# A change to a kernel

A Trainium2 kernel in raw Bass for eight cores. Each change is traced through the code before it is run; then its result is given, and at the end why.

## The inputs

From the reference program:

~~~python
kernel_name = 'mk_hybrid_d1_jaxref_r8_ad1b65'
~~~

The reference program's inputs, by name, type and shape, before any split over the cores:

~~~text
L0_attn_a_x: float32 [4, 1024, 128]
L0_attn_a_w_qkv: float32 [384, 128]
L0_attn_a_b_qkv: float32 [384]
L0_attn_a_w_o: float32 [128, 128]
L0_attn_a_b_o: float32 [128]
L0_attn_b_Wq: float32 [128, 128]
L0_attn_b_bq: float32 [128]
L0_attn_b_Wk: float32 [128, 128]
L0_attn_b_bk: float32 [128]
L0_attn_b_Wv: float32 [128, 128]
L0_attn_b_bv: float32 [128]
L0_attn_b_Wo: float32 [128, 128]
L0_attn_b_bo: float32 [128]
L0_ffn_Wg: float32 [8, 128]
L0_ffn_W1: float32 [8, 352, 128]
L0_ffn_W2: float32 [8, 352, 128]
L0_ffn_W3: float32 [8, 128, 352]
~~~

## The kernel

This version passes the check below. Parts that the changes do not touch are left out, as marked.

~~~python
from contextlib import ExitStack
import concourse.bass as bass
from concourse import mybir
F32 = mybir.dt.float32
F32R = mybir.dt.float32r
I32 = mybir.dt.int32
U32 = mybir.dt.uint32
ALU = mybir.AluOpType
ACT = mybir.ActivationFunctionType
AX_X = mybir.AxisListType.X
CORES = 8
P = 128
B, N, D = 4, 1024, 128
SHARE = CORES // B
OWN = N // SHARE
TILES, OWN_TILES = N // P, OWN // P
E, HID, TOP = 8, 352, 2
# ... lines 18 to 21 left out
CT = 4
CHUNK = CT * P
HID_PARTS = -(-HID // P)
HID_PAD = HID_PARTS * P
# ... lines 26 to 29 left out
MAX_SLOTS = slots(TILES)
EVEN_SLOTS = MAX_SLOTS + MAX_SLOTS % 2
HID_RING = 3
GH = 4
GROUPS = NB // GH
STRIP = P // GH
# ... lines 36 to 38 left out
SCALE = float(DB) ** -0.5
# ... lines 40 to 42 left out
    def sb(self, name, shape, dt=F32):
        return self.ctx.enter_context(self.nc.sbuf_tensor(name, shape, dt))
    def sem(self, name):
        return self.ctx.enter_context(self.nc.semaphore(name))
# ... lines 47 to 56 left out
    for count in shape:
        n *= count
    return n
class Pack:
# ... lines 61 to 63 left out
    def __getitem__(self, name):
        at = 0
# ... lines 66 to 75 left out
class Steps:
    def __init__(self, eng, sem):
        self.eng, self.sem, self.n = eng, sem, 0
    def did(self, ins):
        ins.then_inc(self.sem, 1)
        self.n += 1
        return self.n
    def wait(self, n):
        self.eng.wait_ge(self.sem, n)
# ... lines 85 to 87 left out
    def sb(self, name, shape, dt=F32):
        return self.ctx.enter_context(self.nc.sbuf_tensor(f"{self.tag}_{name}", shape, dt))
    def psum(self, name, shape):
        return self.ctx.enter_context(self.nc.psum_tensor(f"{self.tag}_{name}", shape, F32))
    def sem(self, name):
        return self.c.sem(f"{self.tag}_{name}")
def keep_warm(nc, dst, src, count):
    for _ in range(count):
        nc.tensor.matmul(dst, src[:, 0:P], src, start=True, stop=True)
class Norm:
    def __init__(self, nc, c, tag, tiles, by_pool=False):
# ... lines 99 to 111 left out
    def variances(self, own, tiles):
        nc = self.nc
        own.wait(own.n)
        for t in tiles:
            done = own.did(nc.vector.bn_aggr(self.moments[:, t, :], self.stats[:, t, :]))
        own.wait(done)
        at = slice(tiles[0], tiles[-1] + 1)
        nc.vector.tensor_scalar(self.std[:, at], self.moments[:, at, 1], EPS, None, ALU.add).then_inc(self.var_ready, 1)
    def root_by_pool(self, pool, tiles, count):
        at = slice(tiles[0], tiles[-1] + 1)
        pool.wait_ge(self.var_ready, count)
        self.nc.gpsimd.tensor_tensor(self.std[:, at], self.std[:, at], self.c.minus_half[:, at], ALU.pow).then_inc(self.std_ready, 1)
    def root(self, act, tiles, count):
        at = slice(tiles[0], tiles[-1] + 1)
        act.wait_ge(self.var_ready, count)
        self.nc.scalar.activation(self.std[:, at], self.std[:, at], ACT.Sqrt).then_inc(self.std_ready, 1)
    def invert(self, dve, own, tiles, count):
        at = slice(tiles[0], tiles[-1] + 1)
        dve.wait_ge(self.std_ready, count)
        if self.by_pool:
            return
        own.wait(own.did(self.nc.vector.reciprocal(self.std[:, at], self.std[:, at])))
    def invert_for_scalar(self, dve, own, tiles, count, ready):
        at = slice(tiles[0], tiles[-1] + 1)
        self.invert(dve, own, tiles, count)
        self.nc.vector.scalar_tensor_tensor(out=self.shift[:, at], in0=self.moments[:, at, 0], scalar=-1.0, in1=self.std[:, at],
                                            op0=ALU.mult, op1=ALU.mult).then_inc(ready, 1)
    def apply_by_scalar(self, dst, t):
        return self.nc.scalar.activation(dst, self.c.x[:, t, :], ACT.Identity, bias=self.shift[:, t:t + 1],
                                         scale=self.std[:, t:t + 1])
# ... lines 142 to 144 left out
class Padded:
# ... lines 146 to 148 left out
        def sb(name, shape, dt=F32):
            return ctx.enter_context(nc.sbuf_tensor(name, shape, dt))
        self.k_pad = [[sb(f"k_pad{u}_{h}", [P, N], F32R) for h in range(GH)] for u in range(2)]
        self.v_all = sb("v_all", [P, TILES, NB, STRIP])
        self.hid = [sb(f"hid{u}", [P, HID_PAD]) for u in range(HID_RING)]
    def zero(self, done):
        for hid in self.hid:
            self.nc.gpsimd.memset(hid[:, HID:], 0.0).then_inc(done, 1)
        for pads in self.k_pad:
            for pad in pads:
                self.nc.gpsimd.memset(pad[:].bitcast(F32), 0.0).then_inc(done, 1)
        half = TILES // 2
        for a in (0, half):
            self.nc.gpsimd.memset(self.v_all[:, a:a + half], 0.0).then_inc(done, 1)
def attention_a(nc, c, io, padded, norm, next_norm):
    HALVES = ((0, CT), (CT, TILES))
    with ExitStack() as ctx:
# ... lines 166 to 170 left out
        xnt = s.sb("xnt", [P, N])
# ... lines 172 to 176 left out
        warm = s.sb("warm", [P, CHUNK])
# ... lines 178 to 181 left out
        p_y = [s.psum(f"p_y{u}", [P, CT, D]) for u in range(2)]
        x_in = [s.sem(f"x_in{u}") for u in range(2)]
        first_here = s.sem("first_here")
# ... lines 185 to 201 left out
        later_in = s.sem("later_in")
# ... lines 203 to 207 left out
        def _(sp):
            sp.dma_start(c.x[:, 0:CT, :], io["x"][:, 0:CT, :]).then_inc(x_in[0], 16)
            sp.dma_start(first_in.all[:], io["pack_first"]).then_inc(first_here, 16)
            sp.dma_start(c.x[:, CT:, :], io["x"][:, CT:, :]).then_inc(x_in[1], 16)
            sp.dma_start(fold_in.all[:], io["pack_fold"]).then_inc(fold_here, 16)
            sp.dma_start(c.pack_r.all[:], io["pack_r"]).then_inc(later_in, 16)
            for e in range(0, E, E // 4):
                at = slice(e, e + E // 4)
                sp.dma_start(c.w_in[:, at], io["w_in"][:, at]).then_inc(later_in, 16)
            for e in range(0, E, E // 2):
# ... lines 218 to 224 stand in the diff
            padded.zero(zeroed)
        @block.scalar
        def _(act):
            act.wait_ge(warmed, 1)
            nc.scalar.activation(rooted[:], warm[:, 0:1], ACT.Sqrt)
            for u, (lo, hi) in enumerate(HALVES):
                norm.root(act, range(lo, hi), u + 1)
            for u, (lo, hi) in enumerate(HALVES):
                act.wait_ge(xt_ready, u + 1)
                nc.scalar.activation(xnt[:, lo * P:hi * P], p_t[u][:], ACT.Copy).then_inc(xnt_ready, 1)
            act.wait_ge(vkwo_ready, 1)
            nc.scalar.activation(vk_wo[:], p_fold[:, 1], ACT.Copy).then_inc(vkwo_copied, 1)
            act.wait_ge(fold_ready, 1)
            nc.scalar.activation(fold[:], p_fold[:, 2], ACT.Copy).then_inc(fold_copied, 1)
# ... lines 239 to 242 left out
            next_norm.root(act, range(CT, TILES), 2)
        @block.vector
        def _(dve):
            own = Steps(dve, own_step)
            nc.vector.memset(warm[:], 1.0).then_inc(warmed, 1)
            for u, (lo, hi) in enumerate(HALVES):
                dve.wait_ge(x_in[u], 16)
                norm.statistics(own, range(lo, hi))
            for u, (lo, hi) in enumerate(HALVES):
                norm.invert(dve, own, range(lo, hi), u + 1)
                for t in range(lo, hi):
                    last = norm.apply(xn[:, t, :], t)
                last.then_inc(xn_ready, 1)
            dve.wait_ge(first_here, 16)
            for n in range(TILES):
# ... lines 258 to 260 left out
                nc.vector.tensor_tensor(kv[n % 4][:], p_kv[n % 2][:, 0:2 * D], bkv, ALU.add).then_inc(kv_copied, 1)
            dve.wait_ge(fold_here, 16)
            dve.wait_ge(vk_ready, TILES)
            nc.vector.tensor_tensor(vk[:], p_fold[:, 0], mask, ALU.mult).then_inc(vk_masked, 1)
            dve.wait_ge(fold_copied, 1)
            nc.vector.tensor_tensor(bias[:], p_fold[:, 3], bo, ALU.add).then_inc(biased, 1)
# ... lines 267 to 270 left out
            for u, (lo, hi) in enumerate(HALVES):
                dve.wait_ge(y_ready, u + 1)
                own.wait(own.n)
                nc.vector.tensor_tensor(c.x[:, lo:hi, :], c.x[:, lo:hi, :], p_y[u][:], ALU.add).then_inc(x_done, 1)
# ... lines 275 to 279 left out
        def _(pe):
            def vk_of(n):
                pe.wait_ge(kv_copied, n + 1)
                nc.tensor.matmul(p_fold[:, 0], kv[n % 4][:, D:2 * D], kv[n % 4][:, 0:D],
                                 start=n == 0, stop=n == TILES - 1).then_inc(vk_ready, 1)
            pe.wait_ge(warmed, 1)
            keep_warm(nc, p_y[0][:].rearrange("p t d -> p (t d)"), warm[:], WARM_FIRST)
            pe.wait_ge(first_here, 16)
            for u, (lo, hi) in enumerate(HALVES):
                pe.wait_ge(xn_ready, u + 1)
                for t in range(lo, hi):
                    last = nc.tensor.transpose(p_t[u][:, (t - lo) * P:(t - lo + 1) * P], xn[:, t, :], c.ident)
                last.then_inc(xt_ready, 1)
            for n in range(TILES):
# ... lines 294 to 296 left out
                nc.tensor.matmul(p_kv[n % 2][:, 0:2 * D], xnt[:, n * P:(n + 1) * P], wkv,
# ... lines 298 to 300 left out
            vk_of(TILES - 1)
# ... lines 302 to 308 left out
            for u, (lo, hi) in enumerate(HALVES):
                for t in range(lo, hi):
                    last = nc.tensor.matmul(p_y[u][:, t - lo, :], xnt[:, t * P:(t + 1) * P], fold[:], start=True, stop=True)
                last.then_inc(y_ready, 1)
            keep_warm(nc, p_t[0][:], xnt[:, 0:CHUNK], WARM_LAST)
def feed_forward(nc, c, padded, tag, T, norm, next_norm=None, out=None):
    S = slots(T)
    ROWS = TOP * T * P
    HALF = T // 2
    HALVES = ((0, HALF), (HALF, T))
# ... lines 319 to 336 stand in the diff
        best_atf = s.sb("best_atf", [P, T, TOP])
        onehot = s.sb("onehot", [P, T, TOP, E])
        chosen = s.sb("chosen", [P, E, PITCH], F32R)
        running = s.sb("running", [P, E, PITCH], F32R)
        keep = s.sb("keep", [P, E, PITCH])
        before, ones = s.sb("before", [P, P], F32R), s.sb("ones", [P, P], F32R)
        padded_count = s.sb("padded_count", [P, E + 1])
        minus_round = s.sb("minus_round", [P, E + 1])
        bases = s.sb("bases", [P, E + 1])
        place_of = s.sb("place_of", [P, T, E])
        placed = s.sb("placed", [P, T, TOP, E])
        place = s.sb("place", [P, T, TOP])
        code = s.sb("code", [P, T, TOP])
        minus_low = s.sb("minus_low", [P, T, TOP])
# ... lines 351 to 357 stand in the diff
        expert = s.sb("expert", [1, S], I32)
# ... lines 359 to 370 stand in the diff
        xnt_copied = sem("xnt_copied")
        scores_ready = sem("scores_ready")
        consts_ready = sem("consts_ready")
        chosen_ready = sem("chosen_ready")
        rank_ready = sem("rank_ready")
        item_ready = sem("item_ready")
        table_ready = sem("table_ready")
        index_ready = sem("index_ready")
        expert_ready = sem("expert_ready")
        x_stored = sem("x_stored")
        gathered = [sem(f"gathered{u}") for u in range(AHEAD + 2)]
        both_ready = sem("both_ready")
        silu_done = sem("silu_done")
        mult_done = sem("mult_done")
# ... lines 385 to 393 stand in the diff
        def turns(j):
            hidden, x = 0 <= j - HID_LAG < S, 0 <= j + XT_LEAD < S
# ... lines 396 to 401 stand in the diff
            for u, (lo, hi) in enumerate(HALVES):
# ... lines 403 to 414 stand in the diff
        def _(pool):
# ... lines 416 to 424 stand in the diff
                gather(j)
# ... lines 426 to 438 stand in the diff
            nc.scalar.activation(ones[:], c.pack_r["ones"], ACT.Copy).then_inc(consts_ready, 1)
            for u, (lo, hi) in enumerate(HALVES):
                act.wait_ge(xnt_ready, u + 1)
                nc.scalar.activation(xnt[:, lo * P:hi * P], p_xnt[u][:, 0:HALF * P], ACT.Copy).then_inc(xnt_copied, 1)
            nc.scalar.activation(silu_warm[:], c.ident[:, 0:1], ACT.Silu)
            for j in STEPS:
                if 0 <= j < S:
# ... lines 446 to 454 stand in the diff
                    next_norm.root(act, range(lo, hi), u + 1)
                    if u == 0:
                        for t in range(lo, hi):
                            if t == lo:
                                act.wait_ge(next_shifted, 1)
                            next_norm.apply_by_scalar(c.xn[:, t, :], t)
        @block.vector
        def _(dve):
            own = Steps(dve, own_step)
            def then(ins):
                own.wait(own.did(ins))
            own.did(nc.vector.memset(minus_round[:], -ROUND))
            own.did(nc.vector.memset(padded_count[:, 0:1], ROUND))
            own.did(nc.vector.memset(chosen[:].bitcast(F32), 0.0))
            ones_set = own.did(nc.vector.memset(keep[:], 1.0))
            own.wait(ones_set)
            own.did(nc.vector.memset(keep[:, :, 0:1], 0.0))
            norm.invert(dve, own, range(HALF, T), 2)
            for t in range(HALF, T):
                norm.apply(c.xn[:, t, :], t).then_inc(xn_ready, 1)
            for u, (lo, hi) in enumerate(HALVES):
                score = p_score[u][:, 0:HALF * E].rearrange("p (t e) -> p t e", t=HALF)
                dve.wait_ge(scores_ready, u + 1)
                for t in range(lo, hi):
                    last = own.did(nc.vector.max(best[:, t, :], score[:, t - lo, :]))
                own.wait(last)
                for t in range(lo, hi):
                    own.did(nc.vector.max_index(best_at[:, t, :], best[:, t, :], score[:, t - lo, :]))
            own.wait(own.n)
            then(nc.vector.tensor_copy(best_atf[:], best_at[:, :, 0:TOP]))
            then(nc.vector.tensor_tensor(onehot[:], c.iota.unsqueeze(1).unsqueeze(1).broadcast_to([P, T, TOP, E]),
                                         best_atf[:].unsqueeze(3).broadcast_to([P, T, TOP, E]), ALU.is_equal))
# ... lines 487 to 492 stand in the diff
            then(nc.vector.tensor_tensor_scan(bases[:], padded_count[:], minus_round[:], 0.0, ALU.add, ALU.add))
            then(nc.vector.tensor_tensor(place_of[:], rank[:, 0:T, :], bases[:, 0:E].unsqueeze(1).broadcast_to([P, T, E]), ALU.add))
            then(nc.vector.tensor_tensor(placed[:], onehot[:], place_of[:].unsqueeze(2).broadcast_to([P, T, TOP, E]), ALU.mult))
            then(nc.vector.tensor_reduce(place[:], placed[:], axis=AX_X, op=ALU.add))
            then(nc.vector.tensor_scalar(code[:], place[:], -(P - 1) / 2.0, ROUND, ALU.add, ALU.add))
            then(nc.vector.scalar_tensor_tensor(out=minus_low[:], in0=code[:], scalar=-ROUND, in1=place[:], op0=ALU.add, op1=ALU.subtract))
            items = code[:].rearrange("p t k -> p (t k)")
            then(nc.vector.tensor_tensor(in_slot[:], c.pack_r["slot_code"][:, 0:CODES].unsqueeze(1).broadcast_to([P, ITEMS, CODES]),
                                         items.unsqueeze(2).broadcast_to([P, ITEMS, CODES]), ALU.is_equal))
            own.did(nc.vector.tensor_tensor(
                slot_value[:], in_slot[:], rows.rearrange("p t k -> p (t k)").unsqueeze(2).broadcast_to([P, ITEMS, CODES]), ALU.mult))
            own.wait(own.n)
            low = minus_low[:].rearrange("p t k -> p (t k)")
# ... lines 506 to 549 stand in the diff
                        pe.wait_ge(xn_ready, t - lo + 1)
                    last = nc.tensor.transpose(p_xnt[u][:, (t - lo) * P:(t - lo + 1) * P], c.xn[:, t, :], c.ident)
                last.then_inc(xnt_ready, 1)
            for u, (lo, hi) in enumerate(HALVES):
                pe.wait_ge(xnt_copied, u + 1)
                for t in range(lo, hi):
# ... lines 556 to 584 stand in the diff
                hidden, x = turns(j)
# ... lines 586 to 610 stand in the diff
    UNITS = GROUPS * OWN_TILES // UT
    HALF = N // 2
    PAIR = HALF // UQ
    PAIRS = TILES // PAIR
    SLOTS = GH * PAIRS
    LEAD = 7
    TWICE_AT = (1, 3, 5, 7, 9, 11)
    RING = 3
    O_COPY_AT, O_T_AT, O_AT = 2, 4, 5
    PASS_1 = {(0, i): [LEAD + i] for i in range(SLOTS - LEAD + 1)}
# ... lines 621 to 627 left out
    MAX_T_AT = [at + (1 if step == 0 else 3) for step, at in enumerate(MAX_AT)]
    ADD_MAX_AT = [at + (1 if step == 0 else 4) for step, at in enumerate(MAX_AT)]
    OUT_T_AT, OUT_COPY_AT, OUT_AT, OUT_ADD_AT = 8, 9, 11, 12
    assert UT * GH * 2 == SLOTS and RING * 2 < 8
    with ExitStack() as ctx:
        s = Stage(nc, c, ctx, tag)
        sem = s.sem
        whole = [s.sb(f"whole{u}", [P, HALF]) for u in range(2)]
        xn = c.xn
        xnt = [s.sb(f"xnt{u}", [P, HALF]) for u in range(2)]
# ... lines 638 to 640 left out
        low = [s.sb(f"low{n}", [P, HALF], F32R) for n in range(2)]
# ... lines 642 to 650 left out
        bank = [s.psum(f"bank{n}", [P, HALF]) for n in range(8)]
# ... lines 652 to 696 left out
        x_added = sem("x_added")
# ... lines 698 to 704 left out
        def late(step, slot, after=0):
# ... lines 706 to 725 left out
        def own_strip(h, half):
            at = slice(half * HALF, (half + 1) * HALF)
# ... lines 728 to 733 left out
        def _(sp):
            for g in range(1, GROUPS):
                sp.wait_ge(pool_stack_ready, len(PARTS) * g)
                if g >= 2:
                    sp.wait_ge(st_ready, (g - 1) * SLOTS * OWN_TILES // UT)
                for h in range(GH):
                    sp.dma_start(k_pad[g % 2][h][strip(h), :].bitcast(F32), k_st[g % 2][strip(h), :].bitcast(F32)).then_inc(alone_in[g], 16)
            sp.wait_ge(alone_in[GROUPS - 1], 16 * GH)
        @block.gpsimd
        def _(pool):
# ... lines 744 to 746 left out
            for n in range(FIRST, len(PROJ)):
# ... lines 748 to 755 left out
                nc.gpsimd.tensor_tensor(stack_of(n), whole[n % 2][:], low[n % 2][:].bitcast(F32),
                                        ALU.subtract).then_inc(pool_stack_ready, 1)
                if n == len(PROJ) - 1:
                    own = c.x[:, 0:OWN_TILES, :]
                    pool.wait_ge(bias_copied, 1)
                    nc.gpsimd.tensor_tensor(own, own, bias[:].unsqueeze(1).broadcast_to([P, OWN_TILES, D]),
                                            ALU.add).then_inc(biased, 1)
# ... lines 763 to 765 left out
        def _(act):
            def copy_xt(u):
                act.wait_ge(xt_ready, u + 1)
                nc.scalar.activation(xnt[u][:], bank[3 + u][:], ACT.Copy).then_inc(xnt_ready, 1)
            def alone_of(half):
                act.wait_ge(stack_ready, 2 + half)
                for h in padded.BY_SCALAR:
                    dst, src = own_strip(h, half)
                    nc.scalar.activation(dst, src, ACT.Copy).then_inc(scalar_alone, 1)
            def low_of(n):
# ... lines 776 to 782 left out
                nc.scalar.activation(low[n % 2][:], proj_bank(n)[:], ACT.Identity, bias=low_bias, scale=low_rows).then_inc(low_ready, 1)
# ... lines 784 to 787 left out
            def copy_v(u):
                act.wait_ge(v_ready, u + 1)
                act.wait_ge(ones_ready, 1)
                nc.scalar.activation(v_all[:, u * CT:(u + 1) * CT, :, 0:DB],
                                     bank[3 + u][:].rearrange("p (t h d) -> p t h d", t=CT, h=NB), ACT.Copy).then_inc(v_copied, 1)
            def exp(n):
# ... lines 794 to 796 left out
                nc.scalar.activation(prob[n % (2 * GH)][:].rearrange("p a q -> p (a q)"), e_bank(n)[:], ACT.Exp,
                                     scale=SCALE).then_inc(exp_done, 1)
            def copy_o(n):
# ... lines 800 to 802 left out
                nc.scalar.activation(o_t[n % 2][:], p_o[:, 0:UQ], ACT.Copy).then_inc(o_copied, 1)
            def copy_nat_t(n, src):
                act.wait_ge(nat_t_ready, n + 1)
                nc.scalar.activation(o_nat_t[n][:], src[:, 0:UQ], ACT.Copy).then_inc(nat_t_copied, 1)
# ... lines 807 to 833 left out
        def _(dve):
            own = Steps(dve, own_step)
            def stack(n):
# ... lines 837 to 839 left out
                nc.vector.scalar_tensor_tensor(out=stack_of(n), in0=proj_bank(n)[:], scalar=by_row, in1=low[n % 2][:].bitcast(F32),
                                               op0=ALU.add, op1=ALU.subtract).then_inc(stack_ready, 1)
# ... lines 842 to 849 left out
            def negate_max(u):
# ... lines 851 to 853 left out
                own.wait(own.n)
                own.did(nc.vector.tensor_scalar(rows[:, :, :, MAX_ROW].bitcast(F32R), unit_max[:], -1.0, None, ALU.mult))
                own.wait(own.n)
                nc.vector.scalar_tensor_tensor(out=rows[:, :, :, MAX_ROW + 1].bitcast(F32R), in0=unit_max[:], scalar=-1.0,
                                               in1=rows[:, :, :, MAX_ROW], op0=ALU.mult, op1=ALU.subtract).then_inc(m_ready, 1)
            def add_max(u):
                g, at = unit(u)
                dve.wait_ge(mt_ready, u + 1)
                queries = q_st[g][:, at:at + UQ]
                nc.vector.tensor_tensor(queries, p_m[:, 0:UQ], queries.bitcast(F32), ALU.add).then_inc(qm_ready, 1)
            def scale_output(u):
                g, at = unit(u)
# ... lines 866 to 868 left out
                own.wait(own.n)
                dst = o_nat[:, at // P:at // P + UT, g * GH * DB:(g + 1) * GH * DB].rearrange("p t (h d) -> p t h d", h=GH)
                nc.vector.tensor_tensor(dst, heads[:, :, :, 0:DB], inv_den[:].unsqueeze(3).broadcast_to([P, UT, GH, DB]),
                                        ALU.mult).then_inc(o_done, 1)
            def add_y(n, src):
                dve.wait_ge(y_ready, n + 1)
                tiles = range(n * UT, (n + 1) * UT)
                at = slice(tiles[0], tiles[-1] + 1)
                nc.vector.tensor_tensor(c.x[:, at, :], c.x[:, at, :], src[:, 0:UQ].rearrange("p (t d) -> p t d", t=UT),
                                        ALU.add).then_inc(x_added, 1)
                dve.wait_ge(x_added, n + 1)
                next_norm.statistics(own, tiles)
            norm.invert(dve, own, range(CT, TILES), 2)
            for t in range(CT, TILES):
                last = norm.apply(xn[:, t, :], t)
            last.then_inc(xn_ready, 1)
# ... lines 885 to 894 left out
            nc.vector.tensor_tensor(bias[:], p_m[:, 0:D], c.pack_b["bo_b"], ALU.add).then_inc(bias_copied, 1)
# ... lines 896 to 914 left out
        def _(pe):
            def transposes(u):
                if u:
                    pe.wait_ge(xn_ready, 1)
                for t in range(CT):
                    last = nc.tensor.transpose(bank[3 + u][:, t * P:(t + 1) * P], xn[:, u * CT + t, :], c.ident)
                last.then_inc(xt_ready, 1)
            def project(n):
# ... lines 923 to 939 left out
                nc.tensor.matmul(proj_bank(n)[:], w[:, g, :], xnt[half][:], start=True, stop=True).then_inc(proj_ready, 1)
            def values(u):
                pe.wait_ge(xnt_ready, u + 1)
                for t in range(CT):
                    last = nc.tensor.matmul(bank[3 + u][:, t * P:(t + 1) * P], xnt[u][:, t * P:(t + 1) * P], c.pack_b["wv_b"],
                                            start=True, stop=True)
                last.then_inc(v_ready, 1)
# ... lines 947 to 949 left out
            def scores(n):
                u, t, h, half = tile_of(n)
                g, at = unit(u)
# ... lines 953 to 959 left out
                nc.tensor.matmul(p_s[n % RING][:], q_st[g][:, at + t * P:at + (t + 1) * P],
                                 k_pad[g % 2][h][:, half * HALF:(half + 1) * HALF], start=True, stop=True).then_inc(s_ready, 1)
            def transpose_max(u):
# ... lines 963 to 967 left out
                for t in range(UT):
                    last = nc.tensor.transpose(p_m[:, t * P:(t + 1) * P], neg_max[u % 2][:, t].rearrange("p h r -> p (h r)"), c.ident)
                last.then_inc(mt_ready, 1)
            def scores_t(n):
                u, i = n // SLOTS, n % SLOTS
                g, at = unit(u)
# ... lines 974 to 980 left out
                for a in range(PAIR):
                    first = (pair * PAIR + a) * P
                    last = nc.tensor.matmul(e_bank(n)[:, a * UQ:(a + 1) * UQ], k_pad[g % 2][h][:, first:first + P],
                                            q_st[g][:, at:at + UQ], start=True, stop=True)
                last.then_inc(st_ready, 1)
            def output(u, pair):
# ... lines 987 to 990 left out
                for a in range(PAIR):
                    blk = pair * PAIR + a
                    for h in range(GH):
                        last = nc.tensor.matmul(p_o[STRIP * h:STRIP * (h + 1), 0:UQ], v_all[:, blk, g * GH + h, :],
                                                prob[pair % 2 * GH + h][:, a, :], start=blk == 0, stop=blk == TILES - 1)
                last.then_inc(pv_done, 1)
            def transpose_output(u):
                pe.wait_ge(o_copied, u + 1)
                if u == UNITS - 1:
                    pe.wait_ge(x_added, 1)
                pe.wait_ge(qm_ready, min(u + 2, UNITS))
                pe.wait_ge(whole_ready, max(n for n, at in LATE.items() if at < (u + 2, O_T_AT)) - FIRST + 1)
                for t in range(UT):
                    last = nc.tensor.transpose(p_m[:, t * P:(t + 1) * P], o_t[u % 2][:, t * P:(t + 1) * P], c.ident)
                last.then_inc(ot_ready, 1)
            def transpose_nat(n, dst):
                pe.wait_ge(o_done, UNITS - 1 + n)
                for t in range(UT):
                    last = nc.tensor.transpose(dst[:, t * P:(t + 1) * P], o_nat[:, n * UT + t, :], c.ident)
                last.then_inc(nat_t_ready, 1)
            def project_out(n, dst):
                pe.wait_ge(nat_t_copied, n + 1)
                for t in range(UT):
                    last = nc.tensor.matmul(dst[:, t * D:(t + 1) * D], o_nat_t[n][:, t * P:(t + 1) * P], c.pack_b["wo_b"],
                                            start=True, stop=True)
                last.then_inc(y_ready, 1)
# ... lines 1017 to 1050 left out
            keep_warm(nc, p_e[0][:], q_st[0][:], WARM_LAST)
            transpose_output(UNITS - 1)
            keep_warm(nc, p_e[0][:], q_st[0][:], WARM_LAST)
            transpose_nat(1, p_s[2])
            keep_warm(nc, p_e[0][:], q_st[0][:], WARM_LAST)
            project_out(1, p_s[0])
            keep_warm(nc, p_e[0][:], q_st[0][:], 2 * WARM_LAST)
def program(nc, io, out):
    with ExitStack() as ctx:
        c = Chip(nc, ctx)
        c.x = c.sb("x", [P, TILES, D])
        c.xn = c.sb("xn", [P, TILES, D])
        c.minus_half = c.sb("minus_half", [P, OWN_TILES])
# ... lines 1064 to 1071 stand in the diff
            attention_a(nc, c, io, padded, norms[0], norms[1])
            feed_forward(nc, c, padded, "f1", TILES, norms[1], norms[2])
            softmax_attention(nc, c, "s", norms[2], norms[3], padded)
            feed_forward(nc, c, padded, "f2", OWN_TILES, norms[3], out=out)
def layouts(a):
    import numpy as np
    g = {k: np.asarray(v) for k, v in a.items()}
    w_qkv, b_qkv = g["L0_attn_a_w_qkv"], g["L0_attn_a_b_qkv"]
    wo_a = g["L0_attn_a_w_o"].T.reshape(NA, D // NA, D).transpose(1, 0, 2).reshape(D, D)
    w_in = np.stack([g["L0_ffn_W1"].transpose(2, 0, 1), g["L0_ffn_W2"].transpose(2, 0, 1)], 2)
    w_out = np.zeros((E, HID_PAD, D), np.float32)
    w_out[:, :HID] = g["L0_ffn_W3"].transpose(0, 2, 1)
    w_out = w_out.reshape(E, HID_PARTS, P, D).transpose(2, 0, 1, 3)
# ... lines 1085 to 1091 stand in the diff
    for keys, (name, low) in enumerate((("q", Q_LOW), ("k", K_LOW))):
        w = g[f"L0_attn_b_W{name}"].reshape(D, GROUPS, GH, DB)
        b = g[f"L0_attn_b_b{name}"].reshape(GROUPS, GH, DB)
        for n in range(SPLITS):
            w_b[keys, :, :, :, n * DB:(n + 1) * DB] = w
            bias[keys, 0, :, :, n * DB:(n + 1) * DB] = b
        rows = slice(low * DB, (low + 1) * DB)
        bias[keys, 1, :, :, rows] = b
        low_rows[:, rows, keys] = 1.0
    bias[1, 0, :, :, MAX_ROW:MAX_ROW + MAX_PARTS] = 1.0
    shared = {
        "wkv_a": w_qkv[D:].T, "wq_a": w_qkv[:D], "wo_a": wo_a,
        "bkv_a": np.broadcast_to(b_qkv[D:], (P, 2 * D)), "bq_a": np.broadcast_to(b_qkv[:D, None], (D, P)),
        "bo_a": np.broadcast_to(g["L0_attn_a_b_o"], (P, D)),
        "head_mask": (np.arange(P)[:, None] % NA == np.arange(P)[None, :] % NA).astype(np.float32),
        "ident": np.eye(P, dtype=np.float32),
# ... lines 1108 to 1111 left out
        "bv_b": np.broadcast_to(g["L0_attn_b_bv"][:, None], (D, P)),
        "wo_b": g["L0_attn_b_Wo"],
        "bo_b": np.broadcast_to(g["L0_attn_b_bo"], (P, D)),
        "wg": g["L0_ffn_Wg"].T,
        "w_in": w_in, "w_out": w_out,
        "iota": np.broadcast_to(np.arange(E, dtype=np.float32), (P, E)),
        "before": (token[:, None] < token[None, :]).astype(np.float32),
        "ones": np.ones((P, P), np.float32),
        "minus_iota": np.broadcast_to(-token, (P, P)),
        "slot_code": np.broadcast_to((ROUND + P * np.arange(EVEN_SLOTS)).astype(np.float32), (P, EVEN_SLOTS)),
        "slot_at": np.broadcast_to((P * np.arange(MAX_SLOTS)).astype(np.float32), (P, MAX_SLOTS)),
        "rows1": row_codes(TILES), "rows2": row_codes(OWN_TILES),
    }
    for pack, parts in PACKS.items():
        shared[pack] = np.concatenate([shared.pop(name).reshape(P, -1) for name, _ in parts], 1)
    shared = {k: np.ascontiguousarray(v) for k, v in shared.items()}
    cores = []
    for core in range(CORES):
# ... lines 1130 to 1134 left out
def kernel(**inputs):
# ... lines 1136 to 1145 left out
    parts = [r.results[core]["out"].transpose(1, 0, 2).reshape(OWN, D) for core in range(CORES)]
    return np.concatenate(parts).reshape(B, N, D)
~~~

## The check

Each version is built for the chip and then run in the instruction-level simulator with its race detector on. The run must end, and the outputs must be finite and agree with the reference within bounds. A version can fail by a data race, a semaphore race, a deadlock, NaN or inf, wrong values, a read of memory that it has not written, or a refusal by the build. The simulator fills memory that was never written with NaN and refuses most reads of bytes that still belong to an earlier tile.

## Change 1, to the kernel above

~~~diff
--- before.py
+++ after.py
@@ -218,7 +218,9 @@
                 at = slice(e, e + E // 2)
                 sp.dma_start(c.w_out[:, at], io["w_out"][:, at]).then_inc(later_in, 16)
             sp.dma_start(c.pack_b.all[:], io["pack_b"]).then_inc(later_in, 16)
-            sp.wait_ge(later_in, 16 * 8)
+            sp.wait_ge(first_here, 16)
+            sp.dma_start(c.x_rows[0:1, :], c.ident[0:1, 0:D]).then_inc(later_in, 16)
+            sp.wait_ge(later_in, 16 * 9)
         @block.gpsimd
         def _(pool):
             nc.gpsimd.memset(c.minus_half[:], -0.5).then_inc(zeroed, 1)
@@ -319,18 +321,21 @@
     ITEMS = T * TOP
     CODES = S + S % 2
     AHEAD = 6
-    WARM_RANK, WARM_TABLE, WARM_GATHER = 1, 1, 3
+    WARM_RANK, WARM_TABLE, WARM_GATHER = 1, 2, 1
     PITCH = T + 2
     GROUP = 4
-    XT_LEAD, HID_LAG, DOWN_LAG = 2, 2, 4
-    STEPS = range(-XT_LEAD, S + DOWN_LAG)
+    XT_LEAD, HID_LAG, DOWN_LAG, SUM_LAG = 1, 1, 2, 3
+    SUM_RING = 3
+    SUM_COLS = min(T * P, 512)
+    SUMS = T * P // SUM_COLS
+    STEPS = range(-XT_LEAD, S + SUM_LAG)
     with ExitStack() as ctx:
         s = Stage(nc, c, ctx, tag)
         sem = s.sem
         first = T == TILES
         rows = c.pack_r["rows1" if first else "rows2"]
-        x_rows, y_rows = c.x_rows[0:T * P, :], c.y_rows
-        x_table = x_rows.rearrange("(p t) d -> p t d", t=T)
+        x_rows = c.x_rows[0:1 + T * P, :]
+        x_table = x_rows[1:, :].rearrange("(p t) d -> p t d", t=T)
         xnt = s.sb("xnt", [P, T * P])
         best = s.sb("best", [P, T, 8])
         best_at = s.sb("best_at", [P, T, 8], U32)
@@ -351,7 +356,14 @@
         in_slot = s.sb("in_slot", [P, ITEMS, CODES])
         slot_value = s.sb("slot_value", [P, ITEMS, CODES], F32R)
         at_row = s.sb("at_row", [P, ITEMS, P], F32R)
-        place_index = s.sb("place_index", [P, TOP, T], I32)
+        weight_parts = s.sb("weight_parts", [P, 2, ITEMS], F32R)
+        slot_weight = s.sb("slot_weight", [P, ITEMS, 2, CODES], F32R)
+        token_at = s.sb("token_at", [P, CODES])
+        weight_at = s.sb("weight_at", [P, CODES])
+        token_codes = s.sb("token_codes", [P, T * P])
+        spread = [s.sb(f"spread{u}", [P, T * P], F32R) for u in range(SUM_RING)]
+        y_parts = [s.sb(f"y_parts{u}", [P, 2, D], F32R) for u in range(SUM_RING)]
+        y_sum = [s.sb(f"y_sum{u}", [P, HALF * P]) for u in range(2)]
         x_index = s.sb("x_index", [P, CODES], I32)
         ended = s.sb("ended", [1, S, E - 1])
         experts_over = s.sb("experts_over", [1, S])
@@ -359,12 +371,13 @@
         x_slot = s.sb("x_slot", [P, S, D])
         hid = padded.hid
         turned = [s.sb(f"turned{u}", [P, HID_PAD + P]) for u in range(3)]
-        y_slot = s.sb("y_slot", [P, S, D])
-        y_in = [s.sb(f"y_in{u}", [P, TOP, HALF, D]) for u in range(2)]
         silu_warm = s.sb("silu_warm", [P, 1])
         bank = [s.psum(f"bank{n}", [P, 512]) for n in range(8)]
         p_xnt, p_score, p_rank, p_table = bank[0:2], bank[2:4], bank[4], bank[5]
-        p_gate, p_up, p_turn, p_y = bank[0:2], bank[2:4], bank[4:6], bank[6:8]
+        p_weight = bank[6]
+        p_gate, p_up, p_turn, p_y = bank[0:2], bank[2:4], bank[4], bank[5][:, 0:D]
+        p_sum = [bank[6 + u][:, 0:SUM_COLS] for u in range(SUMS)]
+        p_back = bank[0:2]
         own_step = sem("own_step")
         xn_ready = sem("xn_ready")
         xnt_ready = sem("xnt_ready")
@@ -385,9 +398,16 @@
         turn_ready = sem("turn_ready")
         turn_copied = sem("turn_copied")
         y_ready = sem("y_ready")
-        y_copied = sem("y_copied")
-        y_stored = sem("y_stored")
-        y_here = [sem(f"y_here{u}") for u in range(2)]
+        codes_ready = sem("codes_ready")
+        weights_ready = sem("weights_ready")
+        weight_table_ready = sem("weight_table_ready")
+        weight_at_ready = sem("weight_at_ready")
+        high_done = sem("high_done")
+        low_done = sem("low_done")
+        spread_done = sem("spread_done")
+        summed = sem("summed")
+        sum_copied = [sem(f"sum_copied{u}") for u in range(2)]
+        back_ready = sem("back_ready")
         x_added = sem("x_added")
         next_shifted = sem("next_shifted")
         stored = sem("stored")
@@ -396,6 +416,9 @@
             return hidden, x
         def turned_at(j):
             return j + XT_LEAD + 1
+        def sum_half(u):
+            first = u * HALF * P
+            return p_sum[first // SUM_COLS][:, first % SUM_COLS:first % SUM_COLS + HALF * P]
         block = ctx.enter_context(nc.Block())
         @block.sync
         def _(sp):
@@ -403,12 +426,9 @@
                 if u:
                     sp.wait_ge(xn_ready, HALF)
                 sp.dma_start(x_table[:, lo:hi], c.xn[:, lo:hi, :]).then_inc(x_stored, 16)
-            for j in range(S):
-                sp.wait_ge(y_copied, j + 1)
-                sp.dma_start(y_rows[j * P:(j + 1) * P, :], y_slot[:, j, :]).then_inc(y_stored, 16)
             if out is not None:
                 for u, (lo, hi) in enumerate(HALVES):
-                    sp.wait_ge(x_added, (u + 1) * HALF)
+                    sp.wait_ge(x_added, u + 1)
                     sp.dma_start(out[:, lo:hi, :], c.x[:, lo:hi, :]).then_inc(stored, 16)
                 sp.wait_ge(stored, 32)
         @block.gpsimd
@@ -416,9 +436,9 @@
             def gather(j):
                 nc.gpsimd.indirect_dma_start(x_slot[:, j, :], None, x_rows,
                                              bass.IndirectOffsetOnAxis(ap=x_index[:, j:j + 1].bitcast(U32), axis=0)).then_inc(gathered[j % len(gathered)], 16)
-            def fetch(u, k, t):
-                nc.gpsimd.indirect_dma_start(y_in[u][:, k, t - HALVES[u][0], :], None, y_rows[0:S * P, :],
-                                             bass.IndirectOffsetOnAxis(ap=place_index[:, k, t:t + 1].bitcast(U32), axis=0)).then_inc(y_here[u], 16)
+            for t in range(T):
+                nc.gpsimd.tensor_scalar(token_codes[:, t * P:(t + 1) * P], c.pack_r["minus_iota"], -float(T), float(t + 1),
+                                        ALU.mult, ALU.add).then_inc(codes_ready, 1)
             pool.wait_ge(x_stored, 32)
             pool.wait_ge(index_ready, 1)
             for j in range(AHEAD):
@@ -426,13 +446,8 @@
             for j in range(S):
                 if j + AHEAD < S:
                     if j:
-                        pool.wait_ge(y_copied, j)
+                        pool.wait_ge(high_done, j)
                     gather(j + AHEAD)
-            pool.wait_ge(y_stored, 16 * S)
-            for u, (lo, hi) in enumerate(HALVES):
-                for t in range(lo, hi):
-                    for k in range(TOP):
-                        fetch(u, k, t)
         @block.scalar
         def _(act):
             nc.scalar.activation(before[:], c.pack_r["before"], ACT.Copy).then_inc(consts_ready, 1)
@@ -446,9 +461,16 @@
                     act.wait_ge(both_ready, j + 1)
                     nc.scalar.activation(hid[j % HID_RING][:, 0:HID], p_gate[j % 2][:, 0:HID], ACT.Silu).then_inc(silu_done, 1)
                 done = j - DOWN_LAG
-                if done >= 0:
+                if 0 <= done < S:
+                    if done == 0:
+                        act.wait_ge(weight_at_ready, 1)
                     act.wait_ge(y_ready, done + 1)
-                    nc.scalar.activation(y_slot[:, done, :], p_y[done % 2][:, 0:D], ACT.Copy).then_inc(y_copied, 1)
+                    if done >= SUM_RING:
+                        act.wait_ge(summed, done - SUM_RING + 1)
+                    nc.scalar.activation(y_parts[done % SUM_RING][:, 0, :], p_y, ACT.Copy,
+                                         scale=weight_at[:, done:done + 1]).then_inc(high_done, 1)
+            act.wait_ge(summed, S)
+            nc.scalar.activation(y_sum[0][:], sum_half(0), ACT.Copy).then_inc(sum_copied[0], 1)
             if next_norm is not None:
                 nc.scalar.activation(silu_warm[:], c.ident[:, 0:1], ACT.Sqrt)
                 for u, (lo, hi) in enumerate(HALVES):
@@ -487,6 +509,10 @@
             then(nc.vector.tensor_tensor(chosen[:, :, 1:T + 1].rearrange("p e t -> p t e"), onehot[:, :, 0, :], onehot[:, :, 1, :], ALU.add))
             nc.vector.tensor_tensor_scan(running[:].rearrange("p e t -> p (e t)"), keep[:].rearrange("p e t -> p (e t)"),
                                          chosen[:].bitcast(F32).rearrange("p e t -> p (e t)"), 0.0, ALU.mult, ALU.add).then_inc(chosen_ready, 1)
+            weights = best[:, :, 0:TOP]
+            high, low = (weight_parts[:, n, :].rearrange("p (t k) -> p t k", k=TOP) for n in range(2))
+            then(nc.vector.tensor_copy(high, weights))
+            own.did(nc.vector.tensor_tensor(low, weights, high.bitcast(F32), ALU.subtract))
             dve.wait_ge(rank_ready, 1)
             rank = p_rank[:, 0:E * PITCH].rearrange("p (e t) -> p t e", e=E)
             then(nc.vector.tensor_scalar(padded_count[:, 1:], rank[:, T, :], (P - 1) / 2.0, ROUND, ALU.add, ALU.add))
@@ -506,44 +532,57 @@
             for n in range(0, ITEMS, GROUP):
                 nc.vector.tensor_tensor(at_row[:, n:n + GROUP, :], c.pack_r["minus_iota"].unsqueeze(1).broadcast_to([P, GROUP, P]),
                                         low[:, n:n + GROUP].unsqueeze(2).broadcast_to([P, GROUP, P]), ALU.is_equal).then_inc(item_ready, 1)
+            for n in range(2):
+                nc.vector.tensor_tensor(slot_weight[:, :, n, :], in_slot[:],
+                                        weight_parts[:, n, :].bitcast(F32).unsqueeze(2).broadcast_to([P, ITEMS, CODES]),
+                                        ALU.mult).then_inc(weights_ready, 1)
             dve.wait_ge(table_ready, 1)
             nc.vector.tensor_copy(x_index[:], p_table[:, 0:CODES]).then_inc(index_ready, 1)
-            own.did(nc.vector.tensor_copy(place_index[:].rearrange("p k t -> p t k"), place[:]))
             then(nc.vector.tensor_tensor(ended[:], bases[0:1, 1:E].unsqueeze(1).broadcast_to([1, S, E - 1]),
                                          c.pack_r["slot_at"][0:1, 0:S].unsqueeze(2).broadcast_to([1, S, E - 1]), ALU.is_le))
             then(nc.vector.tensor_reduce(experts_over[:], ended[:], axis=AX_X, op=ALU.add))
             nc.vector.tensor_copy(expert[:], experts_over[:]).then_inc(expert_ready, 1)
+            own.did(nc.vector.tensor_copy(token_at[:], p_table[:, 0:CODES]))
+            dve.wait_ge(weight_table_ready, 1)
+            then(nc.vector.tensor_copy(weight_at[:], p_weight[:, 0:CODES]))
+            nc.vector.tensor_tensor(weight_at[:], weight_at[:], p_weight[:, CODES:2 * CODES], ALU.add).then_inc(weight_at_ready, 1)
+            dve.wait_ge(codes_ready, T)
+            dve.wait_ge(weight_at_ready, 1)
             for j in STEPS:
+                nxt = j - 1
+                if 0 <= nxt < S:
+                    if nxt >= SUM_RING:
+                        dve.wait_ge(summed, nxt - SUM_RING + 1)
+                    nc.vector.tensor_scalar(spread[nxt % SUM_RING][:], token_codes[:], token_at[:, nxt:nxt + 1], None,
+                                            ALU.is_equal).then_inc(spread_done, 1)
+                hidden, x = turns(j)
+                if hidden or x:
+                    dve.wait_ge(turn_ready, turned_at(j))
+                    at = slice(0 if hidden else HID_PAD, HID_PAD + P if x else HID_PAD)
+                    nc.vector.tensor_copy(turned[j % 3][:, at], p_turn[:, at]).then_inc(turn_copied, 1)
                 if 0 <= j < S:
                     dve.wait_ge(silu_done, j + 1)
                     h = hid[j % HID_RING][:, 0:HID]
                     nc.vector.tensor_tensor(h, h, p_up[j % 2][:, 0:HID], ALU.mult).then_inc(mult_done, 1)
-                hidden, x = turns(j)
-                if hidden or x:
-                    dve.wait_ge(turn_ready, turned_at(j))
-                    at = slice(0 if hidden else HID_PAD, HID_PAD + P if x else HID_PAD)
-                    nc.vector.tensor_copy(turned[j % 3][:, at], p_turn[j % 2][:, at]).then_inc(turn_copied, 1)
-            for u, (lo, hi) in enumerate(HALVES):
-                dve.wait_ge(y_here[u], 16 * TOP * HALF)
-                for k in range(TOP):
-                    if k:
-                        own.wait(own.n)
-                    for t in range(lo, hi):
-                        done = nc.vector.scalar_tensor_tensor(out=c.x[:, t, :], in0=y_in[u][:, k, t - lo, :], scalar=best[:, t, k:k + 1],
-                                                              in1=c.x[:, t, :], op0=ALU.mult, op1=ALU.add)
-                        if k:
-                            done.then_inc(x_added, 1)
-                        else:
-                            own.did(done)
+                done = j - DOWN_LAG
+                if 0 <= done < S:
+                    dve.wait_ge(high_done, done + 1)
+                    parts = y_parts[done % SUM_RING]
+                    nc.vector.scalar_tensor_tensor(out=parts[:, 1, :], in0=p_y, scalar=weight_at[:, done:done + 1],
+                                                   in1=parts[:, 0, :].bitcast(F32), op0=ALU.mult, op1=ALU.subtract).then_inc(low_done, 1)
+            dve.wait_ge(summed, S)
+            nc.vector.tensor_copy(y_sum[1][:], sum_half(1)).then_inc(sum_copied[1], 1)
+            for u, (lo, hi) in enumerate(HALVES):
+                dve.wait_ge(back_ready, u + 1)
+                nc.vector.tensor_tensor(c.x[:, lo:hi, :], c.x[:, lo:hi, :], p_back[u][:, 0:HALF * P].rearrange("p (t d) -> p t d", d=D),
+                                        ALU.add).then_inc(x_added, 1)
                 if next_norm is not None:
                     if u:
                         next_norm.invert_for_scalar(dve, own, range(0, HALF), 1, next_shifted)
-                    dve.wait_ge(x_added, (u + 1) * HALF)
+                    dve.wait_ge(x_added, u + 1)
                     next_norm.statistics(own, range(lo, hi))
         @block.tensor
         def _(pe):
-            def warm(count):
-                keep_warm(nc, p_y[1][:], xnt[:, 0:CHUNK], count)
             for u, (lo, hi) in enumerate(HALVES):
                 for t in range(lo, hi):
                     if u:
@@ -556,29 +595,34 @@
                     last = nc.tensor.matmul(p_score[u][:, (t - lo) * E:(t - lo + 1) * E], xnt[:, t * P:(t + 1) * P], c.pack_r["wg"],
                                             start=True, stop=True)
                 last.then_inc(scores_ready, 1)
-            warm(WARM_RANK)
+            keep_warm(nc, bank[7][:], xnt[:, 0:CHUNK], WARM_RANK)
             pe.wait_ge(consts_ready, 2)
             pe.wait_ge(chosen_ready, 1)
             nc.tensor.matmul(p_rank[:, 0:E * PITCH], ones[:], running[:].rearrange("p e t -> p (e t)"),
                              start=True, stop=False, skip_group_check=True)
             nc.tensor.matmul(p_rank[:, 0:E * PITCH].rearrange("p (e t) -> p e t", e=E)[:, :, 0:T], before[:], chosen[:, :, 1:T + 1],
                              start=False, stop=True, skip_group_check=True).then_inc(rank_ready, 1)
-            warm(WARM_TABLE)
+            keep_warm(nc, bank[7][:], xnt[:, 0:CHUNK], WARM_TABLE)
             for n in range(ITEMS):
                 if n % GROUP == 0:
                     pe.wait_ge(item_ready, n // GROUP + 1)
                 last = nc.tensor.matmul(p_table[:, 0:CODES], at_row[:, n, :], slot_value[:, n, :], start=n == 0, stop=n == ITEMS - 1)
             last.then_inc(table_ready, 1)
-            warm(WARM_GATHER)
+            pe.wait_ge(weights_ready, 2)
+            for n in range(ITEMS):
+                last = nc.tensor.matmul(p_weight[:, 0:2 * CODES], at_row[:, n, :], slot_weight[:, n].rearrange("p a s -> p (a s)"),
+                                        start=n == 0, stop=n == ITEMS - 1)
+            last.then_inc(weight_table_ready, 1)
+            keep_warm(nc, bank[7][:], xnt[:, 0:CHUNK], WARM_GATHER)
             pe.wait_ge(expert_ready, 1)
             experts = {}
             for j in STEPS:
                 if 0 <= j < S:
                     experts[j] = pe.value_load(expert[0:1, j:j + 1], min_val=0, max_val=E - 1)
                     pe.wait_ge(turn_copied, turned_at(j - XT_LEAD))
+                    if j >= 2:
+                        pe.wait_ge(mult_done, j - 1)
                     for n, bank_of in enumerate((p_gate, p_up)):
-                        if j >= 2 and n == 0:
-                            pe.wait_ge(mult_done, j - 1)
                         last = nc.tensor.matmul(bank_of[j % 2][:, 0:HID], turned[(j - XT_LEAD) % 3][:, HID_PAD:],
                                                 c.w_in[:, bass.ds(experts[j], 1), n, :].rearrange("p a h -> p (a h)"), start=True, stop=True)
                     last.then_inc(both_ready, 1)
@@ -586,25 +630,40 @@
                 if hidden:
                     pe.wait_ge(mult_done, j - HID_LAG + 1)
                     if j >= S:
-                        pe.wait_ge(turn_copied, turned_at(j - 2))
+                        pe.wait_ge(turn_copied, turned_at(j - 1))
                     for n in range(HID_PARTS):
-                        last = nc.tensor.transpose(p_turn[j % 2][:, n * P:(n + 1) * P], hid[(j - HID_LAG) % HID_RING][:, n * P:(n + 1) * P], c.ident)
+                        last = nc.tensor.transpose(p_turn[:, n * P:(n + 1) * P], hid[(j - HID_LAG) % HID_RING][:, n * P:(n + 1) * P], c.ident)
                 if x:
                     nxt = j + XT_LEAD
                     pe.wait_ge(gathered[nxt % len(gathered)], 16 * (nxt // len(gathered) + 1))
-                    last = nc.tensor.transpose(p_turn[j % 2][:, HID_PAD:HID_PAD + P], x_slot[:, nxt, :], c.ident)
+                    last = nc.tensor.transpose(p_turn[:, HID_PAD:HID_PAD + P], x_slot[:, nxt, :], c.ident)
                 if hidden or x:
                     last.then_inc(turn_ready, 1)
                 done = j - DOWN_LAG
-                if done >= 0:
+                if 0 <= done < S:
                     pe.wait_ge(turn_copied, turned_at(done + HID_LAG))
-                    if done >= 2:
-                        pe.wait_ge(y_copied, done - 1)
+                    if done >= 1:
+                        pe.wait_ge(low_done, done)
                     for n in range(HID_PARTS):
-                        last = nc.tensor.matmul(p_y[done % 2][:, 0:D], turned[(done + HID_LAG) % 3][:, n * P:(n + 1) * P],
+                        last = nc.tensor.matmul(p_y, turned[(done + HID_LAG) % 3][:, n * P:(n + 1) * P],
                                                 c.w_out[:, bass.ds(experts[done], 1), n, :].rearrange("p a d -> p (a d)"),
                                                 start=n == 0, stop=n == HID_PARTS - 1)
                     last.then_inc(y_ready, 1)
+                added = j - SUM_LAG
+                if added >= 0:
+                    pe.wait_ge(spread_done, added + 1)
+                    pe.wait_ge(low_done, added + 1)
+                    for n in range(2):
+                        for m in range(SUMS):
+                            last = nc.tensor.matmul(p_sum[m], y_parts[added % SUM_RING][:, n, :],
+                                                    spread[added % SUM_RING][:, m * SUM_COLS:(m + 1) * SUM_COLS],
+                                                    start=added == 0 and n == 0, stop=added == S - 1 and n == 1)
+                    last.then_inc(summed, 1)
+            for u, (lo, hi) in enumerate(HALVES):
+                pe.wait_ge(sum_copied[u], 1)
+                for t in range(lo, hi):
+                    last = nc.tensor.transpose(p_back[u][:, (t - lo) * P:(t - lo + 1) * P], y_sum[u][:, (t - lo) * P:(t - lo + 1) * P], c.ident)
+                last.then_inc(back_ready, 1)
 def softmax_attention(nc, c, tag, norm, next_norm, padded):
     UT = 2
     UQ = UT * P
@@ -1064,8 +1123,7 @@
         c.pack_first, c.pack_fold, c.pack_r, c.pack_b = (Pack(ctx, nc, name) for name in PACKS)
         c.ident, c.iota = c.pack_first["ident"], c.pack_r["iota"]
         c.w_in, c.w_out = c.sb("w_in", [P, E, 2, HID]), c.sb("w_out", [P, E, HID_PARTS, D])
-        c.x_rows = nc.dram_tensor("x_rows", (TILES * P, D), F32, kind="Internal").ap()
-        c.y_rows = nc.dram_tensor("y_rows", (MAX_SLOTS * P, D), F32, kind="Internal").ap()
+        c.x_rows = nc.dram_tensor("x_rows", (1 + TILES * P, D), F32, kind="Internal").ap()
         norms = [Norm(nc, c, f"n{n}", TILES) for n in range(3)] + [Norm(nc, c, "n3", OWN_TILES, by_pool=True)]
         with ExitStack() as kept:
             padded = Padded(nc, c, kept)
@@ -1085,7 +1143,7 @@
     token = np.arange(P, dtype=np.float32)
     def row_codes(tiles):
         k, t = np.zeros((1, 1, TOP), np.int32), np.arange(tiles)[None, :, None]
-        return (k + token[:, None, None] * tiles + t).astype(np.float32)
+        return (k + token[:, None, None] * tiles + t + 1).astype(np.float32)
     w_b = np.zeros((2, P, GROUPS, GH, STRIP), np.float32)
     bias = np.zeros((2, 2, GROUPS, GH, STRIP), np.float32)
     low_rows = np.zeros((GH, STRIP, 2), np.float32)
~~~

### Trace

1. Hunks in order.
- Attention A, sync queue: a new DMA writes `c.x_rows[0:1]` from `c.ident`. The `later_in` total becomes 16*9.
- Feed-forward constants: lags become 1, 1, 2, 3. `SUM_RING`, `SUM_COLS` and `SUMS` are new, and `x_rows` gains a leading row.
- Buffers: `place_index`, `y_slot` and `y_in` go. `weight_parts`, `slot_weight`, `token_at`, `weight_at`, `token_codes`, `spread`, `y_parts` and `y_sum` come.
- Banks: `p_turn` is bank 4, `p_y` bank 5, `p_weight` bank 6, `p_sum` bank 6 (and 7), `p_back` banks 0 and 1.
- Semaphores: `y_copied`, `y_stored` and `y_here` go; ten or so come.
- Sync, Pool, scalar, vector and tensor streams are rewritten from a scatter/fetch through DRAM to a matmul sum.
- `program` drops `y_rows`; `row_codes` adds 1.

2. Does `later_in` reach 144? There is one pack_r, four `w_in`, two `w_out`, one pack_b and one new DMA: nine. The new DMA reads `c.ident` after `first_here` reaches 16, so its source has landed.

3. Do the row codes agree? Token p of tile t lies at DRAM row 1 + p*T + t, because `x_table` is `x_rows[1:, :]`. `row_codes` gives p*T + t + 1. Pool computes `minus_iota` * -T + (t+1), the same value at column t*P + p. The largest for T=8 is 127*8+8 = 1024, inside 1025 rows. An empty slot sums to 0, gathers the written, finite row 0, has weight 0, and matches no token code.

4. Weight table operands. `high` is a rounded copy of `weights`, waited for by `then`; `low` is `own.did`, and the later `then` calls wait on it before `slot_weight` reads it. `weights_ready` reaches 2 before the matmuls. `p_weight` uses 2*`CODES` columns of one bank. The copy to `weight_at` is waited for, then the sum takes one PSUM input only. DVE then waits for `weight_at_ready`, and ACT waits for it at done == 0. `token_at` is covered by the `then` behind it. These reads are ordered.

5. Bank handovers before the loop. `p_rank` (bank 4) is last read by `place_of`, before `expert_ready`, which PE waits for. `p_table` (bank 5) is read by `token_at` after `expert_ready`; could `p_y` overwrite it? The first `p_y` matmul, j=2, waits for `turn_copied` of `turned_at(1)` = 3, and those copies follow `token_at` with a wait between. `p_weight` is read long before `p_sum` starts at j=3, which needs `low_done` 1. `keep_warm` on bank 7 precedes the sums on PE.

6. Is the single `p_turn` bank safe? At j=-1 PE makes turn 1. At j=0 the gate matmuls wait for `turned_at(-1)` = 1 copy before the next transpose. At a middle j=5 the wait is `turned_at(4)` = 6, the copy of step 4. At j=S it is `turned_at(S-1)` = S+1. Step S+1 has no turn, and its y wait `turned_at(S)` = S+2 equals all the turns made. The ring of three is fine: DVE step j writes over step j-3, whose last readers are PE step j-2, and it waits for `turn_ready` of PE step j.

7. Do the engines block in a cycle? Take step j. PE needs the turn copy, `mult_done` j and `low_done` j-2, all from DVE steps up to j-1. DVE step j copies the turn before it waits for the silu, and `high_done` for j-2 comes from ACT after `y_ready` of PE step j. The spread for nxt=j-1 needs `summed` j-3, made by PE step j-1, which needs `low_done` j-3 from DVE step j-2. ACT needs `summed` j-4. Last, added=S-1 at j=S+2 needs S spreads and S lows, all made. There is no cycle.

8. Gathers: `gather(j + AHEAD)` waits for `high_done` j. Semaphore (j+6)%8 was last used by gather j-2, which PE waited for before y of j-1, so the counts do not mix. `x_slot` has a column per slot and is never reused.

9. `p_y` readers: ACT reads bank 5 after `y_ready`; DVE reads it only after `high_done`; PE rewrites after `low_done`. Each pair is ordered. `y_parts` slot reuse waits for `summed` of done-3.

10. The final sums. ACT has `act.wait_ge(summed, S)` and copies `sum_half(0)`; DVE has `dve.wait_ge(summed, S)` and copies `sum_half(1)`. Which banks? For f1, T=8, `HALF * P` = 512 and `SUM_COLS` = 512, so half 0 is `p_sum[0]` (bank 6) and half 1 is `p_sum[1]` (bank 7). They are apart.
For f2, T=4: `SUM_COLS` = min(512, 512) = 512, `SUMS` = 1, `HALF * P` = 256. `sum_half(0)` is `p_sum[0][:, 0:256]` and `sum_half(1)` is `p_sum[0][:, 256:512]`. Both are in bank 6, on all 128 partitions.

11. Does anything order those two copies? Both engines wait on the same last `summed` increment. ACT's `sum_copied[0]` is waited for only by PE; DVE's `sum_copied[1]` likewise. Before its copy DVE has waited only for `high_done` S, and ACT's `y_sum` copy comes after that. The two copies therefore start together. The Trainium skill's PSUM page states that ScalarE and VectorE on one bank and quadrant at once raise a collision, reads against reads and disjoint columns included. By contrast, attention A makes DVE wait for `fold_copied` before it reads `p_fold[:, 3]`, beside ACT's read of `p_fold[:, 2]`: there the readers of a bank are kept in turn.

12. Remaining places. `p_back[u]` uses banks 0 and 1, whose gate readers are done by `summed` S; DVE adds from bank 0 while PE writes bank 1. Transposing [D, tokens] gives [tokens, D], as the add into `c.x` expects. `x_added` now counts one per half, matching the sync and statistics waits. SBUF grows by some 6 KiB where large buffers leave plenty of room. ACT's Copy with a pointer scale fits the activation form.

13. Weighing: arithmetic, rings and counts close. What remains is bank 6 in f2, read by ACT and DVE with no order between them and released by the same increment. It can only be harmless if the detector ignores two reads of one bank. The forecast is a PSUM bank conflict at the end of f2.

Verdict before the run: it fails with a data race (chance of passing: 36 in 100).

### Result

The version failed with a data race.

~~~text
PsumBankConflict: PSUM bank conflict (core 0): Activation READ(f2_bank6) and the earlier DVE READ(f2_bank6) both use PSUM bank 6, partitions 0-31, and nothing orders them: the earlier instruction is DVE instruction #541 and engine Activation is only synchronized with DVE instructions through #540.
Prior Instruction I-4723 : DVE TensorCopy wait:S[f2_summed]>=15 out=[dt.float32@f2_y_sum1_set:[[256, 128], [1, 256]]] in=[dt.float32@f2_bank6_set+256:[[512, 128], [1, 256]]]  update:S[f2_sum_copied1]++1
Current Instruction I-4529 : ACT Activation wait:S[f2_summed]>=15 out=[dt.float32@f2_y_sum0_set:[[256, 128], [1, 256]]] in=[dt.float32@f2_bank6_set:[[512, 128], [1, 256]], 0, 1, 0] func=ActivationFunctionType.Copy  update:S[f2_sum_copied0]++1
~~~

## Trying a fix

Steps 10 and 11 found this fault: DVE instruction #541 and the ACT copy read halves of `f2_bank6`, and both wait only for `f2_summed` 15. A repair can make one reader wait for the other, only where `SUMS` is 1; `sum_copied[0]` already marks the end of ACT's read.

~~~diff
--- before.py
+++ after.py
@@ -572,4 +572,6 @@
                                                    in1=parts[:, 0, :].bitcast(F32), op0=ALU.mult, op1=ALU.subtract).then_inc(low_done, 1)
             dve.wait_ge(summed, S)
+            if SUMS == 1:
+                dve.wait_ge(sum_copied[0], 1)
             nc.vector.tensor_copy(y_sum[1][:], sum_half(1)).then_inc(sum_copied[1], 1)
             for u, (lo, hi) in enumerate(HALVES):
~~~

In f2 the DVE copy now starts only after ACT's read of bank 6 has completed. ACT's copy waits for `summed` alone, so no cycle forms, and PE meanwhile writes `p_back[0]` in bank 0. The count of `sum_copied[0]` stays one. In f1 the copies use banks 6 and 7 and stay independent. What remains unproved is the short tail of f2 and the comparison of values, which the first stop hid; both look sound. Chance of passing: 89 in 100.

The patched version passed the check.

The run confirms that a wait on `sum_copied[0]` ends the conflict in f2, and that the tail and the values which the first stop hid pass too; the patched version was not run on a chip. The patch cures the fault. It gives up the overlap of the two `y_sum` copies in f2 alone, since `SUMS` is 2 in f1, and keeps the rest of the change.

## Why change 1 failed

The Trainium skill's PSUM page gives the rule that decides the case: two engines may not use one bank and quadrant unordered, reads against reads and disjoint columns included. Before the change Scalar alone drained `p_y`, and Vector summed from `y_in` in SBUF, so no second engine read those banks beside it. A chip could be harmed too: the page measured such overlaps as `PSUM_COLLISION`, status 1004, with wrong data read.

The trace in hindsight. The forecast was right. Steps 10 and 11 decided it, and they hold. Step 12 rests on a guess in "large buffers leave plenty of room": `slots` is left out and the SBUF total cannot be formed. That the version was built and simulated settles that doubt. Step 11's comparison with `p_fold` takes one bank for granted, since that tensor's declaration is left out. The result also settles step 13's doubt whether the detector "ignores two reads of one bank": it does not. The trace named no second fault, and the patched version's pass agrees with the closed steps on rings, counts and deadlock.

To carry over. When a PSUM result is drained by Scalar and Vector in parallel halves and its width depends on a stage's size, compute the bank and the 32-partition quadrants of each half for every stage; halves that share a bank and a quadrant need an order between the readers, even for disjoint columns.
